# A change to a kernel

A Trainium2 kernel in raw Bass. Each change is traced through the code before it is run; then its result is given, and at the end why.

## The inputs

From the reference program:

~~~python
kernel_name = 'mk_decoder_preln_d2_seqx_r4_01ad80'
~~~

The reference program's inputs, by name, type and shape:

~~~text
x: float32 [2, 1024, 256]
ctx_768: float32 [2, 77, 192]
mask_BxS2_bf1: bool [2, 77]
L0_attn_w_qkv: float32 [768, 256]
L0_attn_w_proj: float32 [256, 256]
L0_xattn_Wq: float32 [256, 256]
L0_xattn_Wk: float32 [192, 256]
L0_xattn_Wv: float32 [192, 256]
L0_xattn_Wo: float32 [256, 256]
L0_ffn_Wg: float32 [256, 8]
L0_ffn_bg: float32 [8]
L0_ffn_We: float32 [8, 256, 256]
L0_ffn_be: float32 [8, 256]
L1_attn_Wi: float32 [256, 256]
L1_attn_bi: float32 [256]
L1_attn_Wh: float32 [256, 256]
L1_attn_bh: float32 [256]
L1_xattn_wq: float32 [256, 256]
L1_xattn_bq: float32 [256]
L1_xattn_wk: float32 [192, 256]
L1_xattn_bk: float32 [256]
L1_xattn_wv: float32 [192, 256]
L1_xattn_bv: float32 [256]
L1_xattn_wo: float32 [256, 256]
L1_xattn_bo: float32 [256]
L1_ffn_router_w: float32 [16, 256]
L1_ffn_correction_bias: float32 [16]
L1_ffn_gate_w: float32 [16, 256, 64]
L1_ffn_up_w: float32 [16, 256, 64]
L1_ffn_down_w: float32 [16, 64, 256]
L1_ffn_shared_gate_w: float32 [512, 256]
L1_ffn_shared_up_w: float32 [512, 256]
L1_ffn_shared_down_w: float32 [256, 512]
~~~

## The kernel

This version passes the check below. Parts that the changes do not touch are left out, as marked.

~~~python
from contextlib import ExitStack
import numpy as np
import concourse.bass as bass
from concourse import mybir
F32 = mybir.dt.float32
BF16 = mybir.dt.bfloat16
F16 = mybir.dt.float16
F32R = mybir.dt.float32r
U8 = mybir.dt.uint8
ALU = mybir.AluOpType
ACT = mybir.ActivationFunctionType
AX = mybir.AxisListType
P = 128
B, S, D = 2, 1024, 256
KD = D // P
# ... lines 16 to 18 left out
CH = TC * P
H, DH = 16, 16
HG = 4
NG = H // HG
QD = 32
# ... lines 24 to 36 left out
class Prog:
# ... lines 38 to 42 left out
    def sem(self, name):
        self.sems.append(self.nc.alloc_semaphore(name=name))
        return self.sems[-1]
# ... lines 46 to 49 left out
def acc(pe, out, pairs):
    for n, (lhs, rhs) in enumerate(pairs):
        last = pe.matmul(out, lhs, rhs, start=(n == 0), stop=(n == len(pairs) - 1))
    return last
def constants(g, x):
# ... lines 55 to 63 left out
    g.x_in = [g.sem(f"x_in{c}") for c in range(NC)]
    zeroed, filled = g.sem("zeroed"), g.sem("filled")
# ... lines 66 to 97 left out
class ExpertWeights0:
    def __init__(self, g, ctx, a):
# ... lines 100 to 105 left out
        self.a, self.came, self.count = a, g.sem("experts0_came"), 16 * (3 + KD)
        self.split = g.sem("experts0_split")
# ... lines 108 to 115 left out
    def prepare(self, pool):
        pool.wait_ge(self.came, self.count)
        for i in range(4):
# ... lines 119 to 121 left out
            pool.tensor_tensor(self.we_lo[:, :, cols], self.we[:, :, cols], self.we_hi[:, :, cols], ALU.subtract
                               ).then_inc(self.split, 1)
class RecurrenceWeights:
    def __init__(self, g, ctx, a):
        self.wi = g.sb("wi", [P, KD, D], ctx=ctx)
        self.wh = g.sb("wh", [P, KD, D], ctx=ctx)
        self.nc, self.a, self.came, self.count = g.nc, a, g.sem("recurrence_came"), 16 * 2
# ... lines 129 to 131 left out
class ExpertWeights1:
# ... lines 133 to 137 left out
    def stage_in(self, g, ctx, a):
        self.whole = [g.sb(f"whole{i}", [P, KD, HID], ctx=ctx) for i in range(2)]
        self.a, self.came, self.split = a, g.sem("experts1_came"), g.sem("experts1_split")
# ... lines 141 to 146 left out
    def prepare(self, pool):
        pool.wait_ge(self.came, self.count)
        for i, (w, hi, lo) in enumerate(zip(self.whole, self.hi, self.lo)):
            pool.tensor_copy(hi[:], w[:]).then_inc(self.split, 1)
            pool.wait_ge(self.split, 2 * i + 1)
            pool.tensor_tensor(lo[:], w[:], hi[:], ALU.subtract).then_inc(self.split, 1)
class NextStats:
    def __init__(self, g, n, updated, tile_of):
        self.g, self.updated, self.tile_of = g, updated, tile_of
        self.stats, self.meanvar, self.var_eps, self.rstd = (
            g.sem(f"s{n}_{x}") for x in ("stats", "meanvar", "var_eps", "rstd"))
# ... lines 158 to 187 left out
class Norm:
    def __init__(self, g, n, with_stats=False):
        self.g, self.with_stats = g, with_stats
        if with_stats:
            self.stats, self.meanvar, self.var_eps, self.rstd = (
                g.sem(f"n{n}_{x}") for x in ("stats", "meanvar", "var_eps", "rstd"))
        self.xn, self.turned, self.xnT = g.sem(f"n{n}_xn"), g.sem(f"n{n}_turned"), g.sem(f"n{n}_xnT")
    def normalise(self, v, t):
        g = self.g
        v.tensor_scalar(g.xn[:, t, :], g.x[:, t, :], g.mv[:, t, 0:1], g.rs[:, t:t + 1],
                        ALU.subtract, ALU.mult).then_inc(self.xn, 1)
# ... lines 199 to 225 left out
    def tensor(self, pe, c):
        g = self.g
        for t in range(TC * c, TC * c + TC):
# ... lines 229 to 231 left out
            bank = (g.b4, g.b5)[t % 2]
            for k in range(KD):
                last = pe.transpose(bank[:, k * P:(k + 1) * P], g.xn[:, t, k * P:(k + 1) * P], g.ident[:])
            last.then_inc(self.turned, 1)
    def scalar(self, act, c):
        g = self.g
        for t in range(TC * c, TC * c + TC):
            act.wait_ge(self.turned, t + 1)
            bank = (g.b4, g.b5)[t % 2]
            act.activation(g.xnT[:, :, t * P:(t + 1) * P], bank[:, 0:KD * P].rearrange("p (k n) -> p k n", k=KD),
# ... lines 242 to 245 left out
def project(g, n, w, causal, st):
    g.stage = f"p{n}_"
    nc = g.nc
    with ExitStack() as ctx:
        after_rnn = n == 4
        norm_buffers(g, ctx, over=g.hist[:].rearrange("p k b t -> p (k b t)") if after_rnn else None)
# ... lines 252 to 265 left out
        w_in, made, part1, left, part2, part3, vmade, vcopied, ones = (g.sem(f"p{n}_{s}") for s in (
            "w_in", "made", "part1", "left", "part2", "part3", "vmade", "vcopied", "ones"))
        stored = [g.sem(f"p{n}_stored{r}") for r in range(3)]
        banks = [g.b0[:], g.b1[:], g.b2[:], g.b3[:]]
# ... lines 270 to 278 left out
        back, xup = g.sem(f"p{n}_back"), g.sem(f"p{n}_xup")
        def width(job):
            return CH if job[0] == "x" else B * M2
        with nc.Block() as block:
            @block.sync
            def _(sp):
# ... lines 285 to 297 left out
                for i, job in enumerate(jobs):
                    sp.wait_ge(part3, i + 1)
                    N = width(job)
# ... lines 301 to 315 left out
            def _(pe):
                pe.wait_ge(w_in, 16 * n_w)
                if after_rnn:
                    for t in range(NT):
                        if t >= 2:
                            pe.wait_ge(xup, t - 1)
                        for k in range(KD):
                            last = pe.transpose((g.b6, g.b7)[t % 2][:, k * P:(k + 1) * P],
                                                g.hist[:, k, t // (NT // B), P * (t % (NT // B)):P * (t % (NT // B)) + P],
                                                g.ident[:])
                        last.then_inc(back, 1)
                    pe.wait_ge(xup, NT)
                for i, job in enumerate(jobs):
# ... lines 329 to 342 left out
                    if causal and job[2] == NM - 1:
                        for t in range(TC * job[1], TC * job[1] + TC):
                            if t >= 2:
                                pe.wait_ge(vcopied, t - 1)
                            acc(pe, (g.b6, g.b7)[t % 2][:, 0:D],
                                [(g.xnT[:, k, t * P:(t + 1) * P], wqkv[:, k, 2 * D:3 * D])
                                 for k in range(KD)]).then_inc(vmade, 1)
                    if not causal and i < B:
                        acc(pe, (g.b6, g.b7)[i][0:M2, 0:D], [(cT[:, k, M2 * i:M2 * i + M2], wv[:, k, :])
                                                            for k in range(2)]).then_inc(vmade, 1)
            @block.scalar
            def _(act):
                nv = 0
                for i, job in enumerate(jobs):
                    if job[0] == "x" and job[2] == 0:
                        ln.scalar(act, job[1])
                    N = width(job)
# ... lines 360 to 371 left out
                    if causal and job[2] == NM - 1:
                        for t in range(TC * job[1], TC * job[1] + TC):
# ... lines 374 to 376 left out
                            act.activation(g.va[:, t, :, 0:DH],
                                           (g.b6, g.b7)[t % 2][:, 0:D].rearrange("p (h d) -> p h d", d=DH),
                                           ACT.Copy).then_inc(vcopied, 1)
                    if not causal and i < B:
                        act.wait_ge(vmade, i + 1)
                        act.wait_ge(ones, 1)
                        act.activation(g.vc[0:M2, i, :, 0:DH],
                                       (g.b6, g.b7)[i][0:M2, 0:D].rearrange("p (h d) -> p h d", d=DH),
                                       ACT.Copy).then_inc(vcopied, 1)
            @block.vector
            def _(v):
# ... lines 388 to 393 left out
                def jobs_of(c):
                    for i, job in enumerate(jobs):
                        if (job[1] if job[0] == "x" else -1) != c:
                            continue
                        N = width(job)
# ... lines 399 to 402 left out
                        if bias:
                            b = (bq if job[0] == "x" else bk)[:, job[2]:job[2] + 1]
                            v.scalar_tensor_tensor(out=r, in0=src, scalar=b, in1=p1, op0=ALU.add,
                                                   op1=ALU.subtract).then_inc(left, 1)
                        else:
                            v.tensor_tensor(r, src, p1, ALU.subtract).then_inc(left, 1)
                        v.wait_ge(left, i + 1)
                        v.tensor_copy(parts[:, i % 3, 1, 0:N], r).then_inc(part2, 1)
                if after_rnn:
                    for t in range(NT):
                        v.wait_ge(back, t + 1)
                        v.tensor_tensor(g.x[:, t, :], (g.b6, g.b7)[t % 2][:, 0:D], g.x[:, t, :],
# ... lines 415 to 432 left out
            def _(pool):
# ... lines 434 to 436 left out
                for what, i in order:
# ... lines 438 to 444 left out
                    N = width(jobs[i])
                    r, p2, p3 = rest[:, i % 3, 0:N], parts[:, i % 3, 1, 0:N], parts[:, i % 3, 2, 0:N]
                    pool.wait_ge(part2, i + 1)
                    pool.tensor_tensor(p3, r, p2, ALU.subtract).then_inc(part3, 1)
class Stacks:
    def __init__(self, g, n, causal, mask, ctx):
# ... lines 451 to 457 left out
        self.k_in = [g.sem(f"k{n}_in{b}") for b in range(B)]
        self.q_in = [g.sem(f"q{n}_in{r}") for r in range(self.ring)]
        self.ones_set, self.rows_in = g.sem(f"k{n}_ones_set"), g.sem(f"k{n}_rows_in")
        self.n_rows = 16 * B * (S // CH if causal else 1)
        if mask is not None:
# ... lines 463 to 467 left out
            self.mask_in, self.mask_set, self.k_masked = (
                g.sem(f"k{n}_{x}") for x in ("mask_in", "mask_set", "k_masked"))
    def load_rows(self, g, sp):
# ... lines 471 to 474 left out
        N = CH if self.causal else M2
        sp.wait_ge(self.ones_set, 1)
        src = self.ones[self.r_max:self.rows, 0:N].unsqueeze(1).broadcast_to([3, H, N])
        for b in range(B):
            for half in range(S // CH if self.causal else 1):
                sp.dma_start(self.ks[self.r_max:self.rows, b, :, N * half:N * half + N], src
                             ).then_inc(self.rows_in, 16)
    def set_rows(self, pool):
        pool.memset(self.ones[:], 1.0).then_inc(self.ones_set, 1)
        if self.mask is not None:
# ... lines 485 to 488 left out
            pool.tensor_scalar(self.row_neg[:], self.row[0:1, :].rearrange("p (b t) -> p b t", b=B).unsqueeze(2)
                               .broadcast_to([1, B, HG, M2]), 1.0, BIG, ALU.subtract, ALU.mult
                               ).then_inc(self.mask_set, 1)
            pool.tensor_scalar(self.col_neg[:], self.col_neg[:], 1.0, BIG * SCALE, ALU.subtract, ALU.mult
# ... lines 493 to 502 left out
        for r, (qp, _) in enumerate(COMBOS):
# ... lines 504 to 508 left out
        for r, (_, kp) in enumerate(COMBOS):
# ... lines 510 to 559 left out
def attention(g, n, causal, st, w=None, following=None):
    g.stage = f"a{n}_"
    nc = g.nc
    KP = P if causal else M2
# ... lines 564 to 568 left out
    for p, c in enumerate(chunks):
        for qt in range(TC):
            if causal:
                keys = P * (TC * (c % 2) + qt + 1)
                for h in range(H):
                    for half in range((keys + CH - 1) // CH):
                        first.append((p, qt, h, half, min(CH, keys - CH * half)))
# ... lines 576 to 584 left out
    b7 = [(e[0], e[1]) for e in order if e[0] in ("turn", "norm", "turned") or e[0] == "out" and shares_b7(e[1])]
    def ends_unit(i):
        return i + 1 == len(steps) or steps[i + 1][0] != steps[i][0]
    with ExitStack() as ctx:
# ... lines 589 to 602 left out
        s = {k: g.sem(f"a{n}_{k}") for k in names}
        stats = NextStats(g, n, s["xup"], lambda i: TC * chunks[i // TC] + i % TC)
        m_in = [g.sem(f"a{n}_m_in{r}") for r in range(2)]
# ... lines 606 to 610 left out
        first_banks = (g.b3, g.b4, g.b5) if causal else (g.b2, g.b3, g.b4)
        score_banks = (g.b0, g.b1, g.b2) if causal else (g.b0, g.b1)
        n_first, n_score = len(first_banks), len(score_banks)
        freed_by = {"turn": "nr", "norm": "on", "turned": "onT", "out": "xup"}
        def out_bank(t):
            return g.b7 if shares_b7(t) else g.b5
        def wait_b7(pe, user):
            at = b7.index(user)
            if at:
                kind, u = b7[at - 1]
                pe.wait_ge(s[freed_by[kind]], u + 1)
        with nc.Block() as block:
# ... lines 623 to 649 left out
            def _(pool):
                if causal:
                    routing_constants(g, pool, s["zeroed"], s["filled"])
                for what, u, *_ in order:
                    if what == "turn":
                        pool.wait_ge(s["n2"], u + 1)
                        pool.tensor_tensor(mp[:, u % 2, 2, :], mr[:, u % 2, :], mp[:, u % 2, 1, :],
                                           ALU.subtract).then_inc(s["n3"], 1)
# ... lines 658 to 665 left out
            def _(pe):
                def first_pass(i):
                    p, qt, h, half, N = first[i]
                    c, slot = chunks[p], p % st.ring
                    bank = first_banks[i % n_first]
                    if qt == 0 and h == 0 and half == 0:
# ... lines 672 to 678 left out
                    if causal:
                        diag = CH * half + N == P * (TC * (c % 2) + qt + 1)
                        last = pe.matmul(bank[:, 0:N], qs[0:st.first_rows, slot, h, P * qt:P * qt + P],
                                         ks[0:st.first_rows, c // 2, h, CH * half:CH * half + N],
                                         start=True, stop=not diag)
                        if diag:
                            last = pe.matmul(bank[:, N - P:N], g.identb[:], g.mask_qk[:], start=False, stop=True)
                    else:
                        if masked:
                            pe.matmul(bank[:, 0:HG * M2], st.ones[0:1, 0:P],
                                      st.row_neg[:, c // 2].rearrange("p h t -> p (h t)"), start=True, stop=False)
                        for j in range(HG):
                            last = pe.matmul(bank[:, M2 * j:M2 * j + M2],
# ... lines 692 to 694 left out
                    last.then_inc(s["s1"], 1)
                def turn_max(p):
# ... lines 697 to 701 left out
                    for qt in range(TC):
                        last = pe.transpose(g.b7[0:H, P * qt:P * qt + P], nm[:, p % 2, qt, :], g.ident[:])
                    last.then_inc(s["nmT"], 1)
                def scores(i, h):
# ... lines 706 to 717 left out
                    bank = score_banks[k % n_score]
                    hh = HG * hg + h
                    last = pe.matmul(bank[0:KP, off:CH], ks[0:st.rows, c // 2, hh, P * kb:P * kb + KP],
                                     qs[0:st.rows, p % st.ring, hh, off:CH], start=True, stop=d < 0)
                    if d >= 0:
                        last = pe.matmul(bank[:, off:off + P], g.identb[:], g.mask_kq[:], start=False, stop=True)
                    last.then_inc(s["s2"], 1)
                def values(i):
# ... lines 726 to 732 left out
                    for h in range(HG):
                        last = pe.matmul(g.b6[QD * h:QD * h + QD, off:CH], va[0:KP, tile, HG * hg + h, :],
                                         pr[0:KP, i % 2, h, off:CH], start=(kb == 0), stop=ends_unit(i),
                                         tile_position=(0, QD * h))
                    last.then_inc(s["pv"], 1)
                def norm(u):
                    pe.wait_ge(s["oev"], u + 1)
                    wait_b7(pe, ("norm", u))
                    for qt in range(TC):
                        last = pe.transpose(g.b7[:, P * qt:P * qt + P], osb[:, u % 2, P * qt:P * qt + P], g.ident[:])
                    last.then_inc(s["oT"], 1)
                def turned(t):
                    pe.wait_ge(s["on"], NG * (t // TC + 1))
                    wait_b7(pe, ("turned", t))
                    for k in range(KD):
                        last = pe.transpose(g.b7[:, k * P:(k + 1) * P],
                                            on[:, t // TC % 2, t % TC, k * P:(k + 1) * P], g.ident[:])
                    last.then_inc(s["back"], 1)
# ... lines 751 to 777 left out
            def _(act):
                for what, i, *h in order:
                    if what == "scores":
# ... lines 781 to 787 left out
                        if masked:
                            b = units[u][0] // 2
                            act.activation(out, x, ACT.Exp, bias=st.col_neg[:, b:b + 1], scale=SCALE
                                           ).then_inc(s["exp"], 1)
                        else:
                            act.activation(out, x, ACT.Exp, scale=SCALE).then_inc(s["exp"], 1)
                    if what == "values" and ends_unit(i):
# ... lines 795 to 798 left out
                        act.activation(osb[:, u % 2, :], g.b6[:], ACT.Copy).then_inc(s["oev"], 1)
                    if what == "turned":
# ... lines 801 to 803 left out
                        act.activation(onT[:, i % 2].rearrange("p k n -> p (k n)"), g.b7[:, 0:D],
                                       ACT.Copy).then_inc(s["onT"], 1)
            @block.vector
            def _(v):
                for what, i, *_ in order:
                    if what == "first":
                        p, qt, h, half, N = first[i]
                        bank = first_banks[i % n_first]
                        v.wait_ge(s["s1"], i + 1)
                        if causal:
                            v.tensor_reduce(mxp[:, p % 2, qt, h, half:half + 1], bank[:, 0:N], AX.X,
                                            ALU.max).then_inc(s["max"], 1)
                        else:
                            if qt == 0 and h == 0 and p >= 2:
                                v.wait_ge(s["nmT"], p - 1)
                            v.tensor_reduce(nm[:, p % 2, qt, HG * h:HG * h + HG],
                                            bank[:, 0:N].rearrange("p (h t) -> p h t", h=HG),
                                            AX.X, ALU.max, negate=True).then_inc(s["max"], 1)
                    if what == "max" and causal:
# ... lines 823 to 826 left out
                        for qt in range(TC):
                            last = v.tensor_reduce(nm[:, i % 2, qt, :], mxp[:, i % 2, qt, :, 0:1 + c % 2],
                                                   AX.X, ALU.max, negate=True)
                        last.then_inc(s["nm"], 1)
                    if what == "turn":
# ... lines 832 to 834 left out
                        v.tensor_copy(mp[:, i % 2, 0, :], g.b7[0:H, :]).then_inc(s["n1"], 1)
# ... lines 836 to 838 left out
                        v.tensor_tensor(mr[:, i % 2, :], g.b7[0:H, :], mp[:, i % 2, 0, :],
                                        ALU.subtract).then_inc(s["nr"], 1)
                        v.wait_ge(s["nr"], i + 1)
                        v.tensor_copy(mp[:, i % 2, 1, :], mr[:, i % 2, :]).then_inc(s["n2"], 1)
                    if what == "norm":
                        p, hg = i // NG, i % NG
                        o = g.b7[:].rearrange("p (t h d) -> p t h d", t=TC, h=HG)
# ... lines 846 to 871 left out
def linear_experts(g, n, w, following):
    g.stage = f"f{n}_"
    nc = g.nc
    with ExitStack() as ctx:
# ... lines 876 to 879 left out
        x_hi, x_lo = g.sem(f"f{n}_x_hi"), g.sem(f"f{n}_x_lo")
# ... lines 881 to 888 left out
        gmade, chain, gexp, shifted, wready, wT, wTc, ymade, yused, xup = (g.sem(f"f{n}_{k}") for k in (
            "gmade", "chain", "gexp", "shifted", "wready", "wT", "wTc", "ymade", "yused", "xup"))
        stats = NextStats(g, n, xup, lambda i: i)
        ybank = [g.b0[:], g.b1[:], g.b2[:], g.b3[:]]
        NE = E0 // 2
        with nc.Block() as block:
# ... lines 895 to 899 left out
            def _(pe):
                def gates(c):
# ... lines 902 to 904 left out
                    for t in range(TC * c, TC * c + TC):
                        last = acc(pe, g.b6[:, E0 * (t % TC):E0 * (t % TC) + E0],
                                   [(g.xnT[:, k, t * P:(t + 1) * P], wg[:, k, :]) for k in range(KD)])
                    last.then_inc(gmade, 1)
                ln.tensor(pe, 0)
                gates(0)
                for c in range(NC):
                    pe.wait_ge(x_lo, c + 1)
                    for t in range(TC * c, TC * c + TC):
# ... lines 914 to 921 left out
                        if t % TC == 0:
                            pe.wait_ge(wready, c + 1)
                            for q in range(TC):
                                last = pe.transpose(g.b6[0:E0, P * q:P * q + P], wts[:, TC * c + q, :], g.ident[:])
                            last.then_inc(wT, 1)
                            pe.wait_ge(wTc, c + 1)
                        if t:
                            pe.wait_ge(xup, t)
                        pe.matmul(g.b7[:, 0:D], wtsT[:, c % 2, P * (t % TC):P * (t % TC) + P], be[:],
                                  start=True, stop=True).then_inc(ymade, 1)
                        if t % TC == 1 and c + 1 < NC:
                            ln.tensor(pe, c + 1)
                        if t % TC == 2 and c + 1 < NC:
                            gates(c + 1)
            @block.scalar
            def _(act):
                for c in range(NC):
                    ln.scalar(act, c)
                    act.wait_ge(ln.xnT, TC * (c + 1))
                    cols = slice(CH * c, CH * c + CH)
                    act.activation(xh[:, :, cols], g.xnT[:, :, cols], ACT.Copy).then_inc(x_hi, 1)
                    act.wait_ge(shifted, c + 1)
                    act.activation(gate[:], gate[:], ACT.Exp).then_inc(gexp, 1)
                    act.wait_ge(wT, c + 1)
                    act.activation(wtsT[:, c % 2, :], g.b6[0:E0, :], ACT.Copy).then_inc(wTc, 1)
            @block.gpsimd
            def _(pool):
                for c in range(NC):
                    pool.wait_ge(x_hi, c + 1)
                    cols = slice(CH * c, CH * c + CH)
                    pool.tensor_tensor(xl[:, :, cols], g.xnT[:, :, cols], xh[:, :, cols], ALU.subtract).then_inc(x_lo, 1)
                stats.gpsimd(pool)
            @block.vector
            def _(v):
                count = [0]
                def step(ins):
                    count[0] += 1
                    ins.then_inc(chain, 1)
                    v.wait_ge(chain, count[0])
                ln.vector(v)
                for c in range(NC):
                    v.wait_ge(gmade, c + 1)
                    step(v.tensor_tensor(gate[:], g.b6[:, 0:TC * E0].rearrange("p (t e) -> p t e", e=E0),
                                         bg[:].unsqueeze(1).broadcast_to([P, TC, E0]), ALU.add))
                    step(v.tensor_reduce(top[:], gate[:], AX.X, ALU.max))
                    step(rank_select(v, step, gate[:], g.tie8[:], sel[:], cmp[:], eq[:], E0, TOP0))
                    v.tensor_tensor(gate[:], gate[:], top[:].unsqueeze(2).broadcast_to([P, TC, E0]),
                                    ALU.subtract).then_inc(shifted, 1)
                    v.wait_ge(gexp, c + 1)
                    step(v.tensor_tensor(gate[:], gate[:], sel[:], ALU.mult))
                    step(v.tensor_reduce(top[:], gate[:], AX.X, ALU.add))
                    step(v.reciprocal(top[:], top[:]))
                    v.tensor_tensor(wts[:, TC * c:TC * c + TC, :], gate[:],
                                    top[:].unsqueeze(2).broadcast_to([P, TC, E0]), ALU.mult).then_inc(wready, 1)
                    v.wait_ge(wready, c + 1)
                    for t in range(TC * c, TC * c + TC):
                        for e in range(E0):
                            j = e // 2
                            if e % 2 == 0:
                                v.wait_ge(ymade, (NE + 1) * t + j + 1)
                            ins = v.scalar_tensor_tensor(
                                out=g.x[:, t, :], in0=ybank[j][:, D * (e % 2):D * (e % 2) + D],
                                scalar=wts[:, t, e:e + 1], in1=g.x[:, t, :], op0=ALU.mult, op1=ALU.add)
                            if e % 2:
                                ins.then_inc(yused, 1)
                                v.wait_ge(yused, NE * t + j + 1)
                            else:
                                step(ins)
                        v.wait_ge(ymade, (NE + 1) * (t + 1))
                        v.tensor_tensor(g.x[:, t, :], g.b7[:, 0:D], g.x[:, t, :], ALU.add).then_inc(xup, 1)
                        stats.vector(v, t)
LIFT = 64.0
BLK = 2 * P
NB = S // BLK
def recurrence(g, n, w, following):
    g.stage = f"r{n}_"
    nc = g.nc
    with ExitStack() as ctx:
        norm_buffers(g, ctx)
        wi, wh = w.wi, w.wh
        bb = g.sb("bb", [1, 2, D], ctx=ctx)
        following.stage_in(g, ctx, g.inputs)
        wil = g.sb("wil", [P, KD, D], ctx=ctx)
        bsum = g.sb("bsum", [1, D], ctx=ctx)
        lift_row = g.sb("lift_row", [1, BLK], ctx=ctx)
        whp = g.sb("whp", [P, 2, KD, D], F16, ctx=ctx)
        hp16 = g.sb("hp16", [P, 2, 2, KD, B], F16, ctx=ctx)
# ... lines 1009 to 1016 stand in the diff
                "p (m b t) -> p m b t", m=KD, b=B)
        def column(t):
            return t % BLK // 2
        with nc.Block() as block:
            @block.sync
            def _(sp):
                sp.dma_start(bb[:, 0, :], g.inputs["L1_attn_bi"].partition_broadcast(1)).then_inc(b_came, 16)
                sp.dma_start(bb[:, 1, :], g.inputs["L1_attn_bh"].partition_broadcast(1)).then_inc(b_came, 16)
                following.load(sp)
                sp.wait_ge(following.came, following.count)
            @block.tensor
            def _(pe):
                def inject(j, parity, m, half):
                    out = bank(BLK * j + parity)[:, m, :, 64 * half:64 * half + 64]
                    t0 = BLK // 2 * j + 64 * half
                    for k in range(KD):
                        pe.matmul(out, wil[:, k, m * P:(m + 1) * P], xt[:, k, :, t0:t0 + 64, parity],
                                  start=(m == 0 and half == 0 and k == 0), stop=False, skip_group_check=True)
                    return pe.matmul(out, bsum[0:1, m * P:(m + 1) * P],
                                     lift_row[0:1, 0:B * 64].rearrange("p (b t) -> p b t", b=B),
                                     start=False, stop=True, skip_group_check=True)
                def step(t):
                    def product(a, part, k, m):
# ... lines 1040 to 1055 stand in the diff
                pe.wait_ge(ln.xnT, NT)
                pe.wait_ge(lifted, 1)
                pe.wait_ge(b_in, 1)
                pe.wait_ge(row_in, 1)
                for parity, m, half in pieces:
                    last = inject(0, parity, m, half)
                last.then_inc(started, 1)
                pe.wait_ge(w_lo, 1)
                for t in range(1, S):
                    step(t)
                    at = t % BLK - 96
                    if t // BLK + 1 < NB and at >= 0 and at % 4 == 0 and at // 4 < len(pieces):
                        inject(t // BLK + 1, *pieces[at // 4])
# ... lines 1069 to 1079 stand in the diff
                act.wait_ge(started, 1)
                for t in range(S):
                    step(t)
# ... lines 1083 to 1091 stand in the diff
                v.wait_ge(w_hi, 1)
                v.scalar_tensor_tensor(out=whp[:, 1], in0=wh[:], scalar=LIFT, in1=whp[:, 0], op0=ALU.mult,
                                       op1=ALU.subtract).then_inc(w_lo, 1)
                ln.vector(v)
                for t in range(S - 1):
                    step(t)
            @block.gpsimd
            def _(pool):
                pool.memset(lift_row[:], LIFT).then_inc(row_in, 1)
                following.prepare(pool)
def gated_experts(g, n, w, out):
    g.stage = f"e{n}_"
    nc = g.nc
    with ExitStack() as ctx:
        hT = g.sb("hT", [P, 2, MH, CH], ctx=ctx)
        norm_buffers(g, ctx, over=hT[:, 1].rearrange("p m n -> p (m n)")[:, 0:NT * D])
        wr, cb = w.wr, w.cb
        wd, wd_in = g.sb("wd", [P, MH, D], ctx=ctx), g.sem(f"e{n}_wd_in")
        xh = g.sb("xh", [P, KD, B * S], F32R, ctx=ctx)
        xl = g.sb("xl", [P, KD, B * S], F32R, ctx=ctx)
        x_hi, x_lo = g.sem(f"e{n}_x_hi"), g.sem(f"e{n}_x_lo")
        sc = g.sb("sc", [P, TC, E1], ctx=ctx)
        sb = g.sb("sb", [P, TC, E1], ctx=ctx)
        prs = g.sb("prs", [P, TC, G1, 6], ctx=ctx)
        gs = g.sb("gs", [P, TC, G1], ctx=ctx)
        gm = g.sb("gm", [P, TC, G1], ctx=ctx)
        gmn = g.sb("gmn", [P, TC, G1], ctx=ctx)
        gc = g.sb("gc", [P, TC, G1, G1], ctx=ctx)
        ge = g.sb("ge", [P, TC, G1, G1], ctx=ctx)
        cmp = g.sb("cmp1", [P, TC, E1, E1], ctx=ctx)
        eq = g.sb("eq1", [P, TC, E1, E1], ctx=ctx)
        sel = g.sb("sel1", [P, TC, E1], ctx=ctx)
        tot = g.sb("tot", [P, TC], ctx=ctx)
        comb = g.sb("comb", [P, 2, TC, E1], ctx=ctx)
        cp1 = g.sb("cp1", [E1, CH], BF16, ctx=ctx)
        cr = g.sb("cr", [E1, CH], ctx=ctx)
        cp2 = g.sb("cp2", [E1, CH], BF16, ctx=ctx)
        cps = g.sb("cps", [P, 2, CH], BF16, ctx=ctx)
        sg = g.sb("sg", [P, 2, CH], ctx=ctx)
        ln = Norm(g, n)
        (logits, scored, chain, combed, cT, c1, parted, gmade, umade, bmade, sgd, hmul, hready, ymade,
         xup, stored, zero) = (g.sem(f"e{n}_{k}") for k in (
             "logits", "scored", "chain", "combed", "cT", "c1", "parted", "gmade", "umade", "bmade",
             "sgd", "hmul", "hready", "ymade", "xup", "stored", "zero"))
        NR = MH - MS
        ROUTE_AT = MH - 3
        KR = 2 * QD + E1
        with nc.Block() as block:
            @block.sync
            def _(sp):
                sp.dma_start(wd[:], g.inputs["down"].rearrange("(m p) n -> p m n", p=P)).then_inc(wd_in, 16)
                ov = out.rearrange("(t p) d -> p t d", p=P)
                for c in range(NC):
                    sp.wait_ge(xup, TC * (c + 1))
                    sp.dma_start(ov[:, TC * c:TC * c + TC, :], g.x[:, TC * c:TC * c + TC, :]).then_inc(stored, 16)
                sp.wait_ge(stored, 16 * NC)
            @block.tensor
            def _(pe):
                ln.tensor(pe, 0)
                pe.wait_ge(ln.xnT, TC)
                def route(c):
                    if c:
                        pe.wait_ge(parted, 2 * c)
                    for t in range(TC):
                        last = acc(pe, g.b7[:, E1 * t:E1 * t + E1],
                                   [(g.xnT[:, k, CH * c + P * t:CH * c + P * t + P], wr[:, k, :]) for k in range(KD)])
                    last.then_inc(logits, 1)
                def turn(c):
                    pe.wait_ge(combed, c + 1)
                    for t in range(TC):
                        last = pe.transpose(g.b7[0:E1, P * t:P * t + P], comb[:, c % 2, t, :], g.ident[:])
                    last.then_inc(cT, 1)
                def down(c):
                    pe.wait_ge(wd_in, 16)
                    pe.wait_ge(ln.xnT, NT)
                    pe.wait_ge(hmul, MH * (c + 1))
                    pe.wait_ge(hready, NR * (c + 1))
                    for t in range(TC * c, TC * c + TC):
                        if t >= 2:
                            pe.wait_ge(xup, t - 1)
                        acc(pe, (g.b4, g.b5)[t % 2][:, 0:D],
# ... lines 1173 to 1175 left out
                for c in range(NC):
                    for m in range(MH):
# ... lines 1178 to 1186 left out
                        acc(pe, (g.b0, g.b1)[i % 2][:], products(0)).then_inc(gmade, 1)
                        if i >= 2:
                            pe.wait_ge(hmul, i - 1)
                        acc(pe, (g.b2, g.b3)[i % 2][:], products(1)).then_inc(umade, 1)
# ... lines 1191 to 1194 left out
                        if m >= MS:
# ... lines 1196 to 1199 left out
                            pe.matmul(g.b6[:], g.sel_pair[0:KR, m - MS, :], cps[0:KR, c % 2, :],
# ... lines 1201 to 1208 left out
            def _(act):
# ... lines 1210 to 1214 left out
                def scores(c):
# ... lines 1216 to 1218 left out
                    act.activation(sc[:].rearrange("p t e -> p (t e)"), g.b7[:, 0:TC * E1],
# ... lines 1220 to 1222 left out
                for c in range(NC):
                    for m in range(MH):
# ... lines 1225 to 1228 left out
                        act.activation(sg[:, i % 2, :], (g.b0, g.b1)[i % 2][:], ACT.Silu).then_inc(sgd, 1)
                        if c == 0 and m + 1 < NC:
                            norm(m + 1)
                        if m == MS - 1:
                            act.wait_ge(cT, c + 1)
                            act.activation(cp1[:], g.b7[0:E1, :], ACT.Copy).then_inc(c1, 1)
# ... lines 1235 to 1237 left out
            def _(pool):
                pool.memset(cps[:].rearrange("p a n -> p (a n)"), 0.0).then_inc(zero, 1)
                for c in range(NC):
                    pool.wait_ge(x_hi, c + 1)
                    cols = slice(CH * c, CH * c + CH)
                    pool.tensor_tensor(xl[:, :, cols], g.xnT[:, :, cols], xh[:, :, cols], ALU.subtract).then_inc(x_lo, 1)
            @block.vector
            def _(v):
# ... lines 1246 to 1264 left out
                def choose_experts(c):
                    step(v.tensor_scalar(gmn[:], gm[:], 1.0, BIG, ALU.subtract, ALU.mult))
# ... lines 1267 to 1277 left out
                def parts(c):
                    v.wait_ge(c1, c + 1)
                    v.tensor_tensor(cr[:], g.b7[0:E1, :], cp1[:], ALU.subtract).then_inc(parted, 1)
# ... lines 1281 to 1284 left out
                    v.tensor_tensor(cps[2 * QD:2 * QD + E1, c % 2, :], cr[:], cp2[:], ALU.subtract).then_inc(parted, 1)
                def finish(c):
                    for t in range(TC * c, TC * c + TC):
                        v.wait_ge(ymade, t + 1)
                        v.tensor_tensor(g.x[:, t, :], (g.b4, g.b5)[t % 2][:, 0:D], g.x[:, t, :],
# ... lines 1290 to 1292 left out
                for c in range(NC):
                    for m in range(MH):
# ... lines 1295 to 1300 left out
                        ins = v.tensor_tensor(h, sg[:, i % 2, :], (g.b2, g.b3)[i % 2][:], ALU.mult)
                        ins.then_inc(hmul, 1)
                        if m >= MS:
                            v.wait_ge(hmul, i + 1)
                            v.wait_ge(bmade, NR * c + m - MS + 1)
                            v.tensor_tensor(h, h, g.b6[:], ALU.mult).then_inc(hready, 1)
# ... lines 1307 to 1313 left out
def decoder(nc, a, out):
    with ExitStack() as ctx:
        g = Prog(nc, ctx)
        g.inputs = a
        g.b0, g.b1, g.b2, g.b3, g.b4, g.b5, g.b6, g.b7 = (
# ... lines 1319 to 1351 left out
        with ExitStack() as history:
            g.hist = g.sb("hist", [P, KD, B, S], ctx=history)
# ... lines 1354 to 1398 left out
~~~

## The check

Each version is built for the chip and then run in the instruction-level simulator with its race detector on. The run must end, and the outputs must be finite and agree with the reference within bounds. A version can fail by a data race, a semaphore race, a deadlock, NaN or inf, wrong values, a read of memory that it has not written, or a refusal by the build. The simulator fills memory that was never written with NaN and refuses most reads of bytes that still belong to an earlier tile. The race detector takes semaphore waits and drains, with what follows from them, as order. Queue order serves between TensorE's matmuls and transposes, except in the row-tile case below; on another engine it does not order a compute instruction's write after an earlier compute instruction's read, whatever the distance. It also counts as data races, when nothing orders them, two engines on one PSUM bank and 32-partition quadrant, reads included; two matmuls from different row tiles of one tiling mode into one bank and quadrant; and two Pool instructions in which different Q7 cores both read or both write the same 16 partitions, the cores being counted from each operand's start partition. A wait on an engine's compute instruction covers its earlier compute instructions. Most reads of SBUF or PSUM bytes last written under another tensor's name are refused, padding included.

## Change 1, to the kernel above

~~~diff
--- before.py
+++ after.py
@@ -1009,8 +1009,9 @@
         ln = Norm(g, n)
         lifted, w_hi, w_lo, b_came, b_in, row_in = (g.sem(f"r{n}_{k}") for k in (
             "lifted", "w_hi", "w_lo", "b_came", "b_in", "row_in"))
-        started, hi_ready, full_ready, lo_ready, summed = (g.sem(f"r{n}_{k}") for k in (
-            "started", "hi_ready", "full_ready", "lo_ready", "summed"))
+        started = g.sem(f"r{n}_started")
+        hi_ready, full_ready, lo_ready, summed = ([g.sem(f"r{n}_{k}{m}") for m in range(KD)] for k in (
+            "hi_ready", "full_ready", "lo_ready", "summed"))
         xt = g.xnT[:].rearrange("p k (b t two) -> p k b t two", b=B, two=2)
         def bank(t):
             return (g.b0, g.b1, g.b2, g.b3)[2 * (t // BLK % 2) + t % 2][:].rearrange(
@@ -1040,16 +1041,17 @@
                         return pe.matmul(bank(t)[:, m, :, column(t)], whp[:, a, k, m * P:(m + 1) * P],
                                          hp16[:, (t - 1) % 2, part, k, :], start=False, stop=True,
                                          skip_group_check=True)
-                    pe.wait_ge(hi_ready, t)
                     for k in range(KD):
+                        pe.wait_ge(hi_ready[k], t)
                         for m in range(KD):
                             product(0, 0, k, m)
                             product(1, 0, k, m)
-                    pe.wait_ge(lo_ready, t)
-                    for k in range(KD):
-                        for m in range(KD):
-                            last = product(0, 1, k, m)
-                    last.then_inc(summed, 1)
+                    pe.wait_ge(lo_ready[0], t)
+                    product(0, 1, 0, 0)
+                    product(0, 1, 0, 1)
+                    pe.wait_ge(lo_ready[1], t)
+                    product(0, 1, 1, 0).then_inc(summed[0], 1)
+                    product(0, 1, 1, 1).then_inc(summed[1], 1)
                 pieces = [(parity, m, half) for parity in range(2) for m in range(KD) for half in range(2)]
                 for c in range(NC):
                     ln.tensor(pe, c)
@@ -1069,11 +1071,12 @@
             @block.scalar
             def _(act):
                 def step(t):
-                    z = bank(t)[:, :, :, column(t)]
-                    if t:
-                        act.wait_ge(summed, t)
-                    act.activation(hp16[:, t % 2, 0], z, ACT.Tanh, scale=1 / LIFT).then_inc(hi_ready, 1)
-                    act.activation(g.hist[:, :, :, t], z, ACT.Tanh, scale=1 / LIFT).then_inc(full_ready, 1)
+                    for m in range(KD):
+                        z = bank(t)[:, m, :, column(t)]
+                        if t:
+                            act.wait_ge(summed[m], t)
+                        act.activation(hp16[:, t % 2, 0, m], z, ACT.Tanh, scale=1 / LIFT).then_inc(hi_ready[m], 1)
+                        act.activation(g.hist[:, m, :, t], z, ACT.Tanh, scale=1 / LIFT).then_inc(full_ready[m], 1)
                 act.activation(whp[:, 0], wh[:], ACT.Copy, scale=LIFT).then_inc(w_hi, 1)
                 for c in range(NC):
                     ln.scalar(act, c)
@@ -1083,9 +1086,10 @@
             @block.vector
             def _(v):
                 def step(t):
-                    v.wait_ge(full_ready, t + 1)
-                    v.tensor_tensor(hp16[:, t % 2, 1], g.hist[:, :, :, t], hp16[:, t % 2, 0],
-                                    ALU.subtract).then_inc(lo_ready, 1)
+                    for k in range(KD):
+                        v.wait_ge(full_ready[k], t + 1)
+                        v.tensor_tensor(hp16[:, t % 2, 1, k], g.hist[:, k, :, t], hp16[:, t % 2, 0, k],
+                                        ALU.subtract).then_inc(lo_ready[k], 1)
                 v.tensor_scalar(wil[:], wi[:], LIFT, None, ALU.mult).then_inc(lifted, 1)
                 v.wait_ge(b_came, 32)
                 v.tensor_tensor(bsum[:], bb[:, 0, :], bb[:, 1, :], ALU.add).then_inc(b_in, 1)
~~~

### Trace

1. Hunks in order.
 - Hunk 1: `started` stays one semaphore. `hi_ready, full_ready, lo_ready, summed` become lists of KD = D // P = 2 semaphores each.
 - Hunk 2 (tensor `step`): `hi_ready[k]` is awaited inside the k loop and `lo_ready[0]`, `lo_ready[1]` separately. The last two products increment `summed[0]` and `summed[1]`. It touches `bank(t)`, `whp` and `hp16`.
 - Hunk 3 (scalar `step`): the two Tanh instructions per step become four, one pair per m. They read `bank(t)[:, m, :, column(t)]` and write `hp16[:, t % 2, 0, m]` and `g.hist[:, m, :, t]`.
 - Hunk 4 (vector `step`): one subtract per k into `hp16[:, t % 2, 1, k]`.

2. Semaphore names and counts. Four semaphores become eight, a growth of four. The lines of `Prog` that release them are left out, so no total against the 256 of the core can be formed. The names `r{n}_hi_ready0` and so on are distinct. Each list element has one incrementing engine: scalar for `hi_ready` and `full_ready`, vector for `lo_ready`, tensor for `summed`. No wait can be met by increments from two engines.

3. Shapes of the new operands. `bank(t)` is rearranged as "p (m b t) -> p m b t" with m = 2 and b = 2, so 512 fp32 columns give t = 128. For m = 0 the columns are 0 to 255 and for m = 1 they are 256 to 511. Both halves lie in one 2 KiB bank, on all 128 partitions. `z` becomes [128, 2] with a step of 128 elements. `hp16[:, t % 2, 0, m]` is [128, 2] and `g.hist[:, m, :, t]` is [128, 2] with a step of S = 1024. The shapes agree, and scalar may read PSUM and write SBUF. The vector subtract has [128, 2] operands, all in SBUF and all starting at partition 0. These are legal.

4. Values on the first trips. Can a part be read before it is written?
 - Scalar t = 0: waits `started` >= 1, reads b0 for m = 0, then m = 1. It writes `hp16[:, 0, 0, 0]`, raising `hi_ready[0]` to 1, then `hist`, raising `full_ready[0]` to 1, then the same for m = 1.
 - Vector t = 0: `full_ready[0]` >= 1, subtract into `hp16[:, 0, 1, 0]`, `lo_ready[0]` = 1; then k = 1 the same way. The high part precedes `hist` in the scalar queue, and a wait on an instruction covers its earlier ones, so `full_ready` covers both inputs.
 - Tensor t = 1: `hi_ready[0]` >= 1, four products with k = 0; `hi_ready[1]` >= 1, four with k = 1; `lo_ready[0]` >= 1, two; `lo_ready[1]` >= 1, two.
 The moving operand of every `product(a, part, k, m)` is `hp16[:, (t - 1) % 2, part, k, :]`, exactly the piece whose semaphore was awaited. This closes.

5. Does `summed[m]` cover all terms of column m? For m = 0 the terms are (0,0,k,0), (1,0,k,0) and (0,1,k,0). The last is `product(0, 1, 1, 0)`, which increments `summed[0]`. For m = 1 the last is `product(0, 1, 1, 1)`, which increments `summed[1]`. The Trainium skill's TensorE page states that MATMULs start and complete in program order, so the sum of each m is whole at its signal. The arithmetic is the same set of twelve terms as before. The values close.

6. Reuse of `hp16`. At scalar t = 2, `hp16[:, 0, 0, 0]` is rewritten; its readers were tensor step 1 and vector step 0. Scalar t = 2 waits `summed[0]` >= 2, raised in tensor step 2, after step 1. Tensor step 2 had waited `lo_ready[1]` >= 2, which covers vector steps 0 and 1. Vector t = 2 rewrites `hp16[:, 0, 1, 0]` after `full_ready[0]` >= 3, which is behind that same `summed[0]` wait. A middle trip, t = 512, repeats this with counts of 512. At the last, scalar t = 1023 waits `summed[m]` >= 1023, raised by tensor t = 1023, whose waits of 1023 are met by vector t up to S - 2 = 1022. No deadlock and no buffer race.

7. PSUM between steps. Can tensor step t + 1 meet scalar's reads of step t? `bank` alternates on `t % 2`: t = 1 uses b1, t = 2 uses b0. Step 3 returns to b1 only after `hi_ready[0]` >= 3, which comes from scalar t = 2 and covers every scalar instruction of t = 1. Injected pieces go to the other pair of banks: during t = 96 to 124 they target b2 and b3 while steps use b0 and b1. At the later switch, t = 352 and on inject into b0 and b1, last read at t = 255, long behind `hi_ready`. These close.

8. PSUM inside one step. Formerly scalar waited on `last` of all products of the step, so no tensor write to `bank(t)` remained. Now the two closing lines are `product(0, 1, 1, 0).then_inc(summed[0], 1)` and `product(0, 1, 1, 1).then_inc(summed[1], 1)`. Scalar does `act.wait_ge(summed[0], t)` for m = 0 and at once reads `bank(t)[:, 0, :, column(t)]`. Does anything hold that read until `product(0, 1, 1, 1)` has written?
 - With t = 1: `product(0, 1, 1, 0)` writes b1 columns 0 and 128 and raises `summed[0]` to 1. `product(0, 1, 1, 1)` then writes b1 columns 256 and 384, all four quadrants.
 - Scalar with `summed[0]` >= 1 issues the Tanh into `hp16[:, 1, 0, 0]` and the one into `g.hist[:, 0, :, 1]`, both reading b1 columns 0 and 128, all four quadrants.
 - The wait on `summed[0]` covers matmuls up to `product(0, 1, 1, 0)`, not the one after it. `summed[1]` is awaited only for m = 1, after both reads.
 - In the other direction, the last tensor wait before `product(0, 1, 1, 1)` is `lo_ready[1]` >= 1, which traces back to scalar t = 0 only. No tensor wait lies between the two last products.
 So the write and the two reads are unordered both ways.

9. Do disjoint columns save it? The Trainium skill's PSUM page says that a TensorE write and a ScalarE read on one bank and 32-partition quadrant collide even at disjoint columns, and that guarding must be by bank and quadrant rather than by address. The check counts exactly this pair as a data race. Nothing in the printed lines splits m over different banks or partitions.

10. Weighing. Values, counts, buffer reuse and cross-step bank reuse close. The fault is inside the step: the early release by `summed[0]` lets scalar read `bank(t)` while the m = 1 matmul still has to write the same bank. It is first met at t = 1 in b1 and recurs each step, and no wait removes it on any schedule. The forecast is a data race in the form of a PSUM bank conflict between the tensor and scalar engines.

Verdict before the run: it fails with a data race (chance of passing: 4 in 100).

### Result

The version failed with a data race.

~~~text
PsumBankConflict: PSUM bank conflict (core 0): Activation READ(b1) and the earlier PE WRITE(b1) both use PSUM bank 1, partitions 0-31, and nothing orders them: the earlier instruction is PE instruction #3100 and engine Activation is only synchronized with PE instructions through #3099.
Prior Instruction I-9100 :  PE Matmult out=[dt.float32@b1_set+256:[[512, 128], [128, 2]]] in=[dt.float16@r3_hp16_set+6:[[16, 128], [1, 2]], dt.float16@r3_whp_set+384:[[1024, 128], [1, 128]]] start_tensor_calc=False stop_tensor_calc=True tile_size=(128, 128) tile_position=(0, 0)  update:S[r3_summed1]++1
Current Instruction I-25566 : ACT Activation wait:S[r3_summed0]>=1 out=[dt.float16@r3_hp16_set+8:[[16, 128], [1, 2]]] in=[dt.float32@b1_set:[[512, 128], [128, 2]], 0, 0.015625, 0] func=ActivationFunctionType.Tanh  update:S[r3_hi_ready0]++1
~~~

## Trying a fix

Step 8 found it: PE #3100 is `product(0, 1, 1, 1)`, writing `b1_set+256` and raising `r3_summed1`; ACT I-25566 waited only `r3_summed0`, reaching #3099. Scalar's first read needs the bank's last product, so one `summed` there suffices; the other splits can stay.

~~~diff
--- before.py
+++ after.py
@@ -1010,7 +1010,7 @@
         lifted, w_hi, w_lo, b_came, b_in, row_in = (g.sem(f"r{n}_{k}") for k in (
             "lifted", "w_hi", "w_lo", "b_came", "b_in", "row_in"))
-        started = g.sem(f"r{n}_started")
-        hi_ready, full_ready, lo_ready, summed = ([g.sem(f"r{n}_{k}{m}") for m in range(KD)] for k in (
-            "hi_ready", "full_ready", "lo_ready", "summed"))
+        started, summed = g.sem(f"r{n}_started"), g.sem(f"r{n}_summed")
+        hi_ready, full_ready, lo_ready = ([g.sem(f"r{n}_{k}{m}") for m in range(KD)] for k in (
+            "hi_ready", "full_ready", "lo_ready"))
         xt = g.xnT[:].rearrange("p k (b t two) -> p k b t two", b=B, two=2)
         def bank(t):
@@ -1051,6 +1051,6 @@
                     product(0, 1, 0, 1)
                     pe.wait_ge(lo_ready[1], t)
-                    product(0, 1, 1, 0).then_inc(summed[0], 1)
-                    product(0, 1, 1, 1).then_inc(summed[1], 1)
+                    product(0, 1, 1, 0)
+                    product(0, 1, 1, 1).then_inc(summed, 1)
                 pieces = [(parity, m, half) for parity in range(2) for m in range(KD) for half in range(2)]
                 for c in range(NC):
@@ -1072,8 +1072,8 @@
             def _(act):
                 def step(t):
+                    if t:
+                        act.wait_ge(summed, t)
                     for m in range(KD):
                         z = bank(t)[:, m, :, column(t)]
-                        if t:
-                            act.wait_ge(summed[m], t)
                         act.activation(hp16[:, t % 2, 0, m], z, ACT.Tanh, scale=1 / LIFT).then_inc(hi_ready[m], 1)
                         act.activation(g.hist[:, m, :, t], z, ACT.Tanh, scale=1 / LIFT).then_inc(full_ready[m], 1)
~~~

Both reads of `bank(t)` now follow all twelve products of step t. PE returns to that bank in step t + 2 after `hi_ready[0]` >= t + 2, behind both Tanh pairs of step t. The per-half handoffs of `hi_ready`, `full_ready` and `lo_ready` stay. Counts reach 1023 on both sides of `summed`, and each increment follows the preceding wait through the recurrence. One semaphore fewer is used; only a fault hidden by the first remains a risk. Chance of passing: 95 in 100.

The patched version passed the check.

The run confirms that one `summed`, raised by the last product of the step and awaited before both m, removes the bank conflict and exposes no second fault; the patched version was not run on a chip. Each step has four Tanh reads of `bank(t)`, two for each m, and from t = 1 on all four follow the wait on `summed`. PE returns to the bank in step t + 2 only within a block of BLK steps; after the block's last two steps the next write there, if any, is an injection, such as those from t = 352 on, which is also behind those reads through `hi_ready`. The patch cures the fault and adds no more order than a shared bank needs. It gives up the early release of m = 0 after `product(0, 1, 1, 0)`; keeping that without a further wait to order scalar's m = 0 reads and `product(0, 1, 1, 1)` would need the two m in different banks, a larger change. The split handoffs of `hi_ready`, `full_ready` and `lo_ready` stay.

## Why change 1 failed

Engines have to be kept apart by bank and quadrant, not by columns; the rule is the check's and the Trainium skill's PSUM page's. Before the change, one `last.then_inc(summed, 1)` after all products protected these lines. That page measured a TensorE write against a ScalarE read raising `PSUM_COLLISION` at disjoint columns too, so on a chip the run can end with that error and wrong data; this version was not run there.

The trace in hindsight. The forecast was right. Step 8 decided it by asking what still writes the bank after the early signal, and step 9 gave the rule that column separation does not help; both hold. Recounted: four semaphores become eight, twelve products per step, injections at t = 96 to 124, last vector trip 1022. Step 2 left the semaphore total open because lines of `Prog` are left out; the failing version, with all eight, was built and ran as far as the race, and the patched version needs seven.

To carry over. When one completion signal after a group of matmuls is split into one per output slice, check that no later matmul of the group writes the PSUM bank and quadrant that the early-released engine accesses, unless a wait orders the two; disjoint columns do not separate them.
